# Recurrent step rebuilt: the h·wh product as three-way bf16 splits in its own PSUM banks, merged r/z banks, five-slot memory scan and a new state layout

A Trainium2 kernel in Tile, reviewed for correctness before it was run.

## The reference

~~~python
import numpy as np
import jax
import jax.numpy as jnp
def _softmax(x, axis=-1):
    return jax.nn.softmax(x, axis=axis)
def _gelu(x):
    return jax.nn.gelu(x, approximate=True)
def _silu(x):
    return jax.nn.silu(x)
def _sigmoid(x):
    return jax.nn.sigmoid(x)
def _layernorm(x, axis=-1, eps=1e-05):
    m = jnp.mean(x, axis=axis, keepdims=True)
    v = jnp.var(x, axis=axis, keepdims=True)
    return (x - m) / jnp.sqrt(v + eps)
def _scatter_add(tgt, idx, src, axis=0):
    return tgt.at[idx].add(src)
def _segment_sum(src, seg, n):
    return jax.ops.segment_sum(src, seg, n)
kernel_name = 'mk_cond_resid_d1_seqx_r2_0a40cd'
def setup_inputs(seed: int=0):
    np.random.seed(seed)
    _w = jnp.asarray
    def _rec_inputs():
        import jax
        import jax.numpy as jnp
        _rk = jax.random.key(seed)
        x = -0.000125 + 0.9999 * jax.random.normal(jax.random.fold_in(_rk, 1), (8, 512, 512), jnp.float32)
        _lenS = 512 - jax.random.randint(jax.random.fold_in(_rk, 7), (8,), 0, max(1, 512 // 4) + 1, jnp.int32)
        _lenS2 = 512 - jax.random.randint(jax.random.fold_in(_rk, 8), (8,), 0, max(1, 512 // 4) + 1, jnp.int32)
        cond_1024 = -0.00493535 + 1.00056 * jax.random.normal(jax.random.fold_in(_rk, 11), (8, 512), jnp.float32)
        return (x, cond_1024)
    x, cond_1024 = _rec_inputs()
    def _L0_cond_setup():
        import jax, jax.numpy as jnp
        import numpy as np
        INPUT_DIM = 512
        LATENT_DIM = 512
        key = jax.random.key(seed)
        ks = jax.random.split(key, 8)
        B, T = (64, 256)
        concat_dim = INPUT_DIM + LATENT_DIM
        s = lambda fan_in: 1.0 / np.sqrt(fan_in)
        return {'x': jax.random.normal(ks[0], (B, T, INPUT_DIM), dtype=jnp.float32), 'h0': jax.random.normal(ks[1], (B, LATENT_DIM), dtype=jnp.float32), 'w_W': jax.random.uniform(ks[2], (concat_dim, 2 * LATENT_DIM), jnp.float32, -s(concat_dim), s(concat_dim)), 'w_b': jax.random.uniform(ks[3], (2 * LATENT_DIM,), jnp.float32, -s(concat_dim), s(concat_dim)), 'wx_W': jax.random.uniform(ks[4], (INPUT_DIM, LATENT_DIM), jnp.float32, -s(INPUT_DIM), s(INPUT_DIM)), 'wx_b': jax.random.uniform(ks[5], (LATENT_DIM,), jnp.float32, -s(INPUT_DIM), s(INPUT_DIM)), 'wh_W': jax.random.uniform(ks[6], (LATENT_DIM, LATENT_DIM), jnp.float32, -s(LATENT_DIM), s(LATENT_DIM)), 'wh_b': jax.random.uniform(ks[7], (LATENT_DIM,), jnp.float32, -s(LATENT_DIM), s(LATENT_DIM))}
    _L0_cond_all = _L0_cond_setup()
    _L0_cond_in = {k: v for k, v in _L0_cond_all.items() if k in ('w_W', 'w_b', 'wx_W', 'wx_b', 'wh_W', 'wh_b')}
    del _L0_cond_all
    return {'x': x, 'cond_1024': cond_1024, 'L0_cond_w_W': _L0_cond_in['w_W'], 'L0_cond_w_b': _L0_cond_in['w_b'], 'L0_cond_wx_W': _L0_cond_in['wx_W'], 'L0_cond_wx_b': _L0_cond_in['wx_b'], 'L0_cond_wh_W': _L0_cond_in['wh_W'], 'L0_cond_wh_b': _L0_cond_in['wh_b']}
def reference(x, cond_1024, L0_cond_w_W, L0_cond_w_b, L0_cond_wx_W, L0_cond_wx_b, L0_cond_wh_W, L0_cond_wh_b):
    import jax
    import jax.numpy as jnp
    def _L0_cond_ref(x, h0, w_W, w_b, wx_W, wx_b, wh_W, wh_b):
        import jax, jax.numpy as jnp
        import numpy as np
        INPUT_DIM = 512
        LATENT_DIM = 512
        xT = jnp.swapaxes(x, 0, 1)
        def step(h, x_t):
            fused = jax.nn.sigmoid(jnp.concatenate([x_t, h], axis=-1) @ w_W + w_b)
            hidden_state, output_state = jnp.split(fused, 2, axis=-1)
            memory_state = x_t @ wx_W + wx_b + hidden_state * (h @ wh_W + wh_b)
            h_new = output_state * h + (1.0 - output_state) * jnp.tanh(memory_state)
            return (h_new, h_new)
        _, hs = jax.lax.scan(step, h0, xT)
        return jnp.swapaxes(hs, 0, 1)
    x = x + _L0_cond_ref(x, cond_1024, L0_cond_w_W, L0_cond_w_b, L0_cond_wx_W, L0_cond_wx_b, L0_cond_wh_W, L0_cond_wh_b)
    return x
_drawn_inputs = setup_inputs
def setup_inputs(seed=0):
    import zlib
    import numpy as np
    out = dict(_drawn_inputs(seed))
    spreads = {}
    factors = {'L0_cond_w_b': 25.789, 'L0_cond_wx_b': 2.765, 'L0_cond_wh_b': 5.617}
    for name, (base, spread) in spreads.items():
        noise = np.random.default_rng([zlib.crc32(name.encode()), seed]).standard_normal(out[name].shape)
        drawn = base * np.exp(spread * noise) if base else spread * noise
        out[name] = jnp.asarray(drawn.astype(out[name].dtype))
    for name, factor in factors.items():
        out[name] = (out[name] * factor).astype(out[name].dtype)
    return out
~~~

## The kernel before

This version passed the check below.

~~~python
from contextlib import ExitStack
import concourse.bass as bass
import concourse.tile as tile
from concourse import mybir
from concourse._compat import with_exitstack
F32 = mybir.dt.float32
BF16 = mybir.dt.bfloat16
AF = mybir.ActivationFunctionType
ALU = mybir.AluOpType
PSUM = bass.MemoryType.PSUM
P = 128
NQ = 4
GS = 4
B = 8
HU = 64
DVE_FILL = 23
IDLE = 3
LAST = 4
SYNC = mybir.DependencyInfo(mybir.DependencyClass.Sync, mybir.DependencyReason.DATA)
ORDER = "A0 B0 A1 A2 A3 B1 B2 B3 C0 C1 C2 C3"
FIRST = "A0 x A1 x A2 x A3 B0 B1 B2 B3 C0 C1 C2 C3"
BANKS = {"A": 192, "B": 128, "C": 64}
HALF = 192
AL, BE = (0, slice(64, 256)), (0, slice(256, 448))
GA, DE = (1, slice(64, 256)), (1, slice(256, 448))
XP = {"A": slice(0, 192), "X": slice(192, 320), "C": slice(320, 384), "B": slice(384, 512)}
@with_exitstack
def tile_cond_rnn_residual(
    ctx: ExitStack,
    tc: tile.TileContext,
    x: bass.AP,
    xh: bass.AP,
    wx_d: bass.AP,
    wa_d: bass.AP,
    wb_d: bass.AP,
    wb3_d: bass.AP,
    bias_d: bass.AP,
    out: bass.AP,
    TC: int,
):
    nc = tc.nc
    NCH = x.shape[0]
    T = NCH * TC
    NG = T // GS
    const = ctx.enter_context(tc.tile_pool(name="const", bufs=1))
    xin_p = ctx.enter_context(tc.tile_pool(name="xin", bufs=4))
    out_p = ctx.enter_context(tc.tile_pool(name="outp", bufs=3))
    work = ctx.enter_context(tc.tile_pool(name="work", bufs=4))
    psum = ctx.enter_context(tc.tile_pool(name="psum", bufs=1, space=PSUM))
    xins = {}
    NX = NQ * TC * B // 2
    head = const.tile([P, NX + NQ * B], F32, name="head")
    nc.scalar.dma_start(out=head, in_=xh)
    hin = head[:, NX:].rearrange("p (k b) -> p k b", k=NQ)
    def load_x(c, half=slice(0, 2)):
        if c < NCH:
            if c not in xins:
                xins[c] = xin_p.tile([P, 2, NQ, TC * B // 2], F32, tag="xin", name=f"xin_{c}")
            nc.sync.dma_start(
                out=xins[c][:, half], in_=x[c].rearrange("p (e k n) -> p e k n", e=2, k=NQ)[:, half]
            )
    def x_of(c, k, t, n):
        e, t = divmod(t, TC // 2)
        if c == 0 and e == 0:
            first = head[:, :NX].rearrange("p (k n) -> p k n", k=NQ)
            return first[:, k, t * B : (t + n) * B]
        return xins[c][:, e, k, t * B : (t + n) * B]
    rows4 = const.tile([P, 512], F32, name="rows4")
    nc.vector.memset(rows4, 0.0)
    nc.scalar.dma_start(out=rows4[0:128:32], in_=bias_d)
    wx = const.tile([P, NQ, NQ, 384], F32, name="wx")
    for k in range(NQ):
        nc.sync.dma_start(out=wx[:, k], in_=wx_d[k])
    wa = const.tile([P, NQ, NQ, 192], F32, name="wa")
    for k in range(NQ):
        nc.sync.dma_start(out=wa[:, k], in_=wa_d[k])
    wb = const.tile([P, NQ, NQ, 192], F32, name="wb")
    nc.sync.dma_start(out=wb[:, :3], in_=wb_d)
    nc.sync.dma_start(out=wb[:, 3], in_=wb3_d)
    def wh(bank, k, j):
        return wa[:, k, j] if bank == "A" else wb[:, k, j, {"C": slice(0, 64), "B": slice(64, 192)}[bank]]
    load_x(0, 1)
    def pair(n, name, rows, slots):
        return const.tile([P, 2, rows, slots], F32, name=name).rearrange("p c n s -> p n c s")
    NH = 2 * GS
    hT = [[pair(n, f"hT{n}{i}", 32, 3) for i in range(NH)] for n in "AB"]
    md0 = [[pair(n, f"md0{n}{i}", 32, 2) for i in range(2)] for n in "AB"]
    md1 = [[pair(n, f"md1{n}{i}", 32, 2) for i in range(2)] for n in "AB"]
    hd0 = [[pair(n, f"hd0{n}{i}", B, 3) for i in range(2)] for n in "AB"]
    zeros = const.tile([P, 512], F32, name="zeros")
    nc.vector.memset(zeros, 0.0)
    none = const.tile([P, 128], BF16, name="none")
    nc.vector.memset(none, 0.0)
    ones = const.tile([P, NQ, 32], F32, name="ones")
    nc.vector.memset(ones, 0.0)
    for j in range(NQ):
        nc.vector.memset(ones[32 * j : 32 * j + 1, j], 1.0)
    nc.scalar.activation(const.tile([P, 1], F32, name="table"), zeros[:, :1], AF.Sigmoid)
    for n, t_ in enumerate(hd0[0] + hd0[1] + md0[0] + md0[1] + hT[0] + hT[1]):
        (nc.vector if n < DVE_FILL else nc.gpsimd).memset(t_, 0.0)
    for t_ in hd0[0] + hd0[1]:
        nc.gpsimd.memset(t_[:, :, :, 1], -1.0)
    idle = const.tile([P, IDLE], F32, name="idle")
    tw = [const.tile([P, 2, NQ, HALF], F32, name=f"tw{n}") for n in range(4)]
    sx = [[const.tile([P, 2, GS * B], F32, name=f"sx{n}{q}") for q in range(2)] for n in range(4)]
    step_bias = const.tile([P, HALF], F32, name="stepbias")
    even = const.tile([P, 256], F32, name="even")
    odd = [const.tile([P, 256], F32, name=f"odd{q}") for q in range(2)]
    both = const.tile([P, HALF], F32, name="both")
    def state(hf, i, slot=2):
        s = i % GS
        return hT[hf][i % NH][:, B * s : B * s + B, :, slot]
    ctx.enter_context(tc.manual_schedule())
    banks = [
        {n: psum.tile([P, w], F32, name=f"{n}{q}") for n, w in BANKS.items()}
        for q in range(2)
    ]
    xps = [psum.tile([P, 512], F32, name=f"xp{q}") for q in range(2)]
    def mm(out_, lhsT, rhs, start=False):
        nc.tensor.matmul(
            out_, lhsT, rhs, start=start, stop=False, skip_group_check=True
        )
    for t_ in list(banks[0].values()) + list(banks[1].values()):
        mm(t_, none, none[:, :1].broadcast_to([P, t_.shape[1]]), start=True)
    def warm():
        mm(xps[1], zeros[:, :128], zeros)
    mm(xps[1], zeros[:, :128], zeros, start=True)
    warm()
    mm(xps[0], ones.rearrange("p j m -> p (j m)"), rows4, start=True)
    bias = const.tile([P, 512], F32, name="bias")
    nc.vector.tensor_copy(bias, xps[0])
    for hf in range(2):
        for slot in (0, 2):
            nc.vector.tensor_copy(
                state(hf, 0, slot), hin[:, 2 * hf : 2 * hf + 2].rearrange("p c b -> p b c")
            )
    turn = [0]
    written = {}
    def act(key, out_, in_, func, **kw):
        inst = nc.scalar.activation(out_, in_, func, **kw).ins
        if key in written:
            tc.declare_no_dep(inst, written[key], reason="ordered through VectorE")
        written[key] = inst
        return inst
    def seed(g):
        nc.scalar.copy(xps[g % 2], bias)
    def prefill(g):
        c, t0 = divmod(g * GS, TC)
        for k in range(NQ):
            for j in range(NQ):
                mm(
                    xps[g % 2][32 * j : 32 * j + 32, 64:448],
                    x_of(c, k, t0, GS),
                    wx[:, k, j, :],
                )
            yield
    def late(g):
        if g == 0:
            return xps[0][:, 256:512]
        return even if g % 2 == 0 else odd[g // 2 % 2]
    def part(g, c0, c1):
        return late(g)[:, c0 - 256 : c1 - 256] if c0 >= 256 else xps[g % 2][:, c0:c1]
    def spread(g, names):
        for n in names:
            nc.scalar.copy(banks[g % 2][n], part(g, XP[n].start, XP[n].stop))
    def turn_x(g, e):
        c0 = XP["X"].start + 32 * e
        nc.vector.transpose(md1[e // 2][g % 2][:, :, e % 2, 1], part(g, c0, c0 + 32))
    def reg(r):
        return xps[r[0]][:, r[1]]
    def wx_of(kh, ch):
        return wx[:, 2 * kh : 2 * kh + 2, :, HALF * ch : HALF * ch + HALF]
    def x_half(o, n, kh):
        return x_of(o // 2, slice(2 * kh, 2 * kh + 2), 8 * (o % 2) + GS * n, GS)
    def weight_sum(n, k=slice(0, 2), j=None):
        a, b = [
            (wx_of(0, 1), wx_of(0, 0)),
            (wx_of(1, 1), tw[0]),
            (wx_of(1, 1), wx_of(0, 1)),
            (wx_of(1, 0), tw[1]),
        ][n]
        at = (slice(0, P), k, slice(0, NQ) if j is None else slice(2 * j, 2 * j + 2))
        nc.vector.tensor_tensor(tw[n][at], a[at], b[at], ALU.subtract)
    def x_sum(o, n):
        t_ = [q[o % 2] for q in sx]
        a, b, op = [
            (x_half(o, 1, 0), x_half(o, 1, 1), ALU.add),
            (t_[0], x_half(o, 0, 0), ALU.subtract),
            (x_half(o, 0, 0), x_half(o, 1, 0), ALU.subtract),
            (x_half(o, 0, 1), t_[1], ALU.subtract),
        ][n]
        nc.gpsimd.tensor_tensor(t_[n], a, b, op)
    def products(o):
        t_ = [q[o % 2] for q in sx]
        for to, lhs, rhs in (
            (AL, x_half(o, 0, 0), wx_of(0, 0)),
            (DE, t_[0], tw[0]),
            (BE, t_[1], tw[1]),
            (AL, x_half(o, 0, 1), wx_of(1, 0)),
            (GA, t_[2], tw[2]),
            (BE, t_[3], wx_of(1, 1)),
            (GA, x_half(o, 1, 1), tw[3]),
        ):
            for k in range(2):
                for j in range(NQ):
                    mm(reg(to)[32 * j : 32 * j + 32], lhs[:, k], rhs[:, k, j])
                    yield
    def take(it, n=None):
        while n is None or n > 0:
            if next(it, it) is it:
                return
            n = None if n is None else n - 1
    def x_side():
        for o in range(2, NG // 2):
            yield from products(o)
    seed(1)
    take(prefill(0))
    warm()
    later = x_side()
    first = {g: prefill(g) for g in (1, 2, 3)}
    weight_sum(0)
    weight_sum(2)
    spread(0, "BCA")
    for e in range(NQ):
        turn_x(0, e)
    pool_done = {}
    for i in range(T):
        g, s = divmod(i, GS)
        c, t = divmod(i, TC)
        ps = banks[g % 2]
        if t == 0 and c > 0:
            load_x(c + 3)
        if t == 0:
            ot = out_p.tile([P, TC, NQ, B], F32, tag="ot", name=f"ot_{c}")
        for n in (ORDER if i else FIRST).split():
            if n == "x":
                take(first[1], 1)
                continue
            bank, k = n[0], int(n[1])
            hs = hT[k // 2][i % NH][:, :, k % 2, 2]
            for j in range(NQ):
                j = (j + turn[0]) % NQ
                to = ps[bank] if i or bank != "A" else xps[0][:, XP["A"]]
                mm(to[32 * j : 32 * j + 32, :], hs, wh(bank, k, j))
        if i < 5:
            take(first[(i + 3) // 2], 2)
        else:
            take(later, 7)
            turn[0] += 7
        rows = slice(B * s, B * s + B)
        def scan(c_, out_, d0, d1):
            return nc.vector.tensor_tensor_scan(
                *[t_[:, :, c_].rearrange("p n c s -> p (n c s)") for t_ in (out_, d0, d1)],
                0.0,
                ALU.mult,
                ALU.add,
            ).ins
        pa = ps["A"] if i else xps[0][:, XP["A"]]
        raw = {
            "h": (pa[:, :HU], ps["B"][:, HU:]),
            "z": (pa[:, HU : 2 * HU], ps["C"]),
            "r": (pa[:, 2 * HU :], ps["B"][:, :HU]),
        }
        def turned(n, hf):
            t_ = work.tile([P, 2, 32], F32, tag=f"t{n}{hf}", name=f"t{n}{hf}_{i}")
            inst = nc.vector.transpose(t_.rearrange("p c n -> p (c n)"), raw[n][hf]).ins
            return t_[:, :, rows], inst
        r_done = [None, None]
        h_done = [None, None]
        def turn_r(hf):
            tr, _ = turned("r", hf)
            r_done[hf] = act(
                ("r", hf, g % 2, s),
                md0[hf][g % 2][:, rows, :, 1].rearrange("p n c -> p c n"),
                tr,
                AF.Sigmoid,
            )
        def turn_h(hf):
            inst = nc.vector.transpose(
                md1[hf][g % 2][:, :, :, 0].rearrange("p n c -> p c n"), raw["h"][hf]
            ).ins
            h_done[hf] = inst
            if hf == 0 and i + 1 - NH in pool_done:
                tc.add_manual_dep(inst, pool_done[i + 1 - NH].name, SYNC)
        def turn_z(hf):
            tz, _ = turned("z", hf)
            if hf == 0:
                inst = nc.vector.memset(idle[:, IDLE - 1 :], 0.0).ins
                tc.add_manual_dep(inst, h_done[0].name, SYNC)
            act(
                ("zc", hf, i % 2),
                hd0[hf][i % 2][:, :, :, 2].rearrange("p n c -> p c n"),
                tz,
                AF.Sigmoid,
                scale=-1.0,
            )
        ms = [
            work.tile([P, 2, B, 2], F32, tag=f"m{hf}", name=f"m{hf}_{i}").rearrange("p c n s -> p n c s")
            for hf in range(2)
        ]
        def memory(hf, q):
            c_ = slice(q, q + 1)
            scan(c_, ms[hf], md0[hf][g % 2][:, rows], md1[hf][g % 2][:, rows])
            act(("n", hf, q, i % NH), state(hf, i, 1)[:, :, c_], ms[hf][:, :, c_, 1], AF.Tanh)
        def update(hf, q):
            s1 = (i + 1) % GS
            new = hT[hf][(i + 1) % NH][:, B * s1 : B * s1 + B]
            return scan(slice(q, q + 1), new, hd0[hf][i % 2], hT[hf][i % NH][:, rows])
        turn_r(0)
        turn_h(0)
        turn_z(0)
        memory(0, 0)
        memory(0, 1)
        turn_r(1)
        turn_h(1)
        update(0, 0)
        turn_z(1)
        tc.add_manual_dep(update(0, 1), r_done[1].name, SYNC)
        if i == 0:
            seed(2)
        if i == T - 1:
            nc.gpsimd.tensor_tensor(
                ot[:, t, :2, :].rearrange("p c n -> p n c"),
                x_of(c, slice(0, 2), t, 1).rearrange("p c n -> p n c"),
                state(0, T),
                ALU.add,
            )
        memory(1, 0)
        memory(1, 1)
        update(1, 0)
        update(1, 1)
        for hf in range(2):
            act(("h", hf, (i + 1) % NH), state(hf, i + 1, 0), state(hf, i + 1), AF.Copy)
        if i < 3:
            load_x(i + 1)
        o, u = divmod(i, 2 * GS)
        nxt, two = o + 1 < NG // 2, o + 2 < NG // 2
        if i == 0:
            nc.scalar.copy(odd[0], xps[1][:, 256:512])
            spread(1, "A")
            turn_x(1, 0)
        ahead = 2 * o + (1 if u < 3 else 2 if u < 7 else 3)
        if ahead < NG:
            turn_x(ahead, (u + 1) % GS)
        if u == 0:
            spread(2 * o + 1, "B")
            if o and nxt:
                nc.scalar.copy(reg(GA), reg(BE))
        elif u == 1:
            spread(2 * o + 1, "C")
        elif u == 2 and o == 0:
            seed(3)
            nc.scalar.copy(even, xps[0][:, 256:512])
        elif u == 2 and nxt:
            last = odd[(o + 1) % 2][:, :HALF]
            nc.vector.tensor_tensor(last, reg(GA), both, ALU.add)
        elif u == 3 and nxt:
            if o:
                nc.vector.tensor_tensor(even[:, :HALF], reg(BE), both, ALU.add)
            spread(2 * o + 2, "A")
        elif u == 4 and nxt:
            if o == 0:
                nc.scalar.copy(odd[1], xps[1][:, 256:512])
            spread(2 * o + 2, "B")
            if two:
                nc.scalar.copy(reg(AL), bias[:, AL[1]])
                x_sum(o + 2, 0)
        elif u == 5 and nxt:
            spread(2 * o + 2, "C")
            if two:
                nc.scalar.copy(reg(DE), step_bias)
                x_sum(o + 2, 1)
        elif u == 6 and two:
            nc.scalar.copy(reg(BE), reg(AL))
            x_sum(o + 2, 2)
        elif u == 7 and nxt:
            spread(2 * o + 3, "A")
            if two:
                nc.scalar.copy(both, reg(DE))
                x_sum(o + 2, 3)
        if 1 <= i < 9:
            weight_sum(1 if i < 5 else 3, *divmod((i - 1) % 4, 2))
        if i == 4:
            nc.gpsimd.tensor_tensor(step_bias, bias[:, BE[1]], bias[:, AL[1]], ALU.subtract)
        for n in range(IDLE - 1):
            nc.vector.memset(idle[:, n : n + 1], 0.0)
        def add(hf, engine):
            return engine.tensor_tensor(
                ot[:, t, 2 * hf : 2 * hf + 2, :].rearrange("p c n -> p n c"),
                x_of(c, slice(2 * hf, 2 * hf + 2), t, 1).rearrange("p c n -> p n c"),
                state(hf, i + 1),
                ALU.add,
            ).ins
        def store(t0):
            n = NQ * B
            nc.sync.dma_start(
                out=out[c][:, n * t0 : n * (t + 1)],
                in_=ot[:, t0 : t + 1].rearrange("p t k b -> p (t k b)"),
            )
        if i == T - 1:
            add(1, nc.vector)
            store(TC - LAST)
            continue
        for hf in (1, 0):
            pool_done[i + 1] = add(hf, nc.gpsimd)
        if c == NCH - 1:
            if t == TC - LAST - 1:
                store(0)
        elif t == TC - 1:
            store(0)
            xins.pop(c)
_OUTS = [((8, 512, 512), "float32")]
def kernel(**inputs):
    import numpy as _np
    import concourse.bacc as _bacc
    import concourse.tile as _tile
    from concourse import mybir as _mybir
    from concourse.bass_utils import run_bass_kernel_spmd as _run
    f = {k: _np.ascontiguousarray(v) for k, v in inputs.items()}
    x = f["x"]
    Bn, T, D = x.shape
    TC = 16
    NCH = T // TC
    c_ = _np.ascontiguousarray
    def units(a):
        a = a.reshape((4, 4, 32) + a.shape[1:])
        a = _np.moveaxis(a, 1, 2)
        return a.reshape((128, 4) + a.shape[3:])
    w, wxm, whm = f["L0_cond_w_W"], f["L0_cond_wx_W"], f["L0_cond_wh_W"]
    wb_, wxb, whb = f["L0_cond_w_b"], f["L0_cond_wx_b"], f["L0_cond_wh_b"]
    def quads(a):
        return a.reshape(-1, 4, 128)
    def cat(*parts):
        return _np.concatenate([quads(a)[:, :, u] for a, u in parts], 2)
    half_a, half_b, both = slice(0, 64), slice(64, 128), slice(0, 128)
    r, z = w[:, :512], w[:, 512:]
    def chunks(a):
        return c_(units(a).swapaxes(0, 1))
    wx_d = chunks(cat((z[:D], half_a), (r[:D], half_a), (wxm, both), (z[:D], half_b), (r[:D], half_b)))
    wa_d = chunks(cat((whm, half_a), (z[D:], half_a), (r[D:], half_a)))
    wb = units(cat((z[D:], half_b), (r[D:], half_b), (whm, half_b)))
    wb_d, wb3_d = c_(wb[:, :3]), c_(wb[:, 3])
    rb, zb = wb_[:512], wb_[512:]
    bias_d = c_(
        cat((whb, half_a), (zb, half_a), (rb, half_a), (wxb, both), (zb, half_b), (rb, half_b), (whb, half_b))[0]
    )
    xd = units(_np.moveaxis(x, 2, 0))
    xd = xd.reshape(128, 4, Bn, NCH, 2, TC // 2).transpose(3, 0, 4, 1, 5, 2)
    xd = c_(xd).reshape(NCH, 128, 4 * TC * Bn)
    h0 = units(f["cond_1024"].T).reshape(128, 4 * Bn)
    xh_d = c_(_np.concatenate([xd[0, :, : 2 * TC * Bn], h0], 1))
    nc = _bacc.Bacc("TRN2", target_bir_lowering=False, num_devices=1)
    arrays, args = {}, []
    for name, a in (
        ("x", xd), ("xh", xh_d), ("wx", wx_d), ("wa", wa_d), ("wb", wb_d), ("wb3", wb3_d), ("bias", bias_d),
    ):
        arrays[f"in_{name}_dram"] = a
        args.append(
            nc.dram_tensor(f"in_{name}_dram", a.shape, _mybir.dt.from_np(a.dtype), kind="ExternalInput").ap()
        )
    args.append(nc.dram_tensor("out_0_dram", xd.shape, _mybir.dt.float32, kind="ExternalOutput").ap())
    with _tile.TileContext(nc) as tc:
        tile_cond_rnn_residual(tc, *args, TC)
    o = _run(nc, [arrays], core_ids=[0]).results[0]["out_0_dram"]
    o = o.reshape(NCH, 4, 32, TC, 4, Bn).transpose(5, 0, 3, 1, 4, 2)
    return c_(o).reshape(Bn, T, D)
~~~

## The change

The change takes the `h @ wh_W` product out of the slow fp32 matmuls. The state and `wh` are each split into three bf16 pieces, and all nine piece products go through bf16 matmuls into two dedicated PSUM banks. Rows 24 to 31 of each quadrant in those banks hold the bias permanently, so one transpose delivers three partial sums and the bias to a five-slot scan that adds them, multiplies by r and adds the x term. The r and z gates now share one 128-column bank per half, so each half needs a single gate transpose, and the idle VectorE fillers and the third bank disappear.

~~~diff
--- before.py
+++ after.py
@@ -12,29 +12,28 @@
 NQ = 4
 GS = 4
 B = 8
 HU = 64
-DVE_FILL = 23
-IDLE = 3
+DVE_FILL = 24
 LAST = 4
 SYNC = mybir.DependencyInfo(mybir.DependencyClass.Sync, mybir.DependencyReason.DATA)
-ORDER = "A0 B0 A1 A2 A3 B1 B2 B3 C0 C1 C2 C3"
-FIRST = "A0 x A1 x A2 x A3 B0 B1 B2 B3 C0 C1 C2 C3"
-BANKS = {"A": 192, "B": 128, "C": 64}
+ORDER = "A0 B0 A1 B1 A2 A3 a0 a1 a2 a3 B2 B3 b0 b1 b2 b3"
+FIRST = "a0 a1 a2 a3 b0 b1 b2 b3 A0 x A1 x A2 x A3 B0 B1 B2 B3"
+ROWS = 96
+NE = 5
 HALF = 192
 AL, BE = (0, slice(64, 256)), (0, slice(256, 448))
 GA, DE = (1, slice(64, 256)), (1, slice(256, 448))
-XP = {"A": slice(0, 192), "X": slice(192, 320), "C": slice(320, 384), "B": slice(384, 512)}
+XP = {"A": slice(64, 192), "X": slice(192, 320), "B": slice(320, 448)}
 @with_exitstack
 def tile_cond_rnn_residual(
     ctx: ExitStack,
     tc: tile.TileContext,
     x: bass.AP,
     xh: bass.AP,
     wx_d: bass.AP,
-    wa_d: bass.AP,
-    wb_d: bass.AP,
-    wb3_d: bass.AP,
+    wh_d: bass.AP,
+    wrz_d: bass.AP,
     bias_d: bass.AP,
     out: bass.AP,
     TC: int,
 ):
@@ -70,24 +69,25 @@
     nc.scalar.dma_start(out=rows4[0:128:32], in_=bias_d)
     wx = const.tile([P, NQ, NQ, 384], F32, name="wx")
     for k in range(NQ):
         nc.sync.dma_start(out=wx[:, k], in_=wx_d[k])
-    wa = const.tile([P, NQ, NQ, 192], F32, name="wa")
+    whole = const.tile([P, NQ, NQ, 128], F32, name="whole")
     for k in range(NQ):
-        nc.sync.dma_start(out=wa[:, k], in_=wa_d[k])
-    wb = const.tile([P, NQ, NQ, 192], F32, name="wb")
-    nc.sync.dma_start(out=wb[:, :3], in_=wb_d)
-    nc.sync.dma_start(out=wb[:, 3], in_=wb3_d)
-    def wh(bank, k, j):
-        return wa[:, k, j] if bank == "A" else wb[:, k, j, {"C": slice(0, 64), "B": slice(64, 192)}[bank]]
+        nc.sync.dma_start(out=whole[:, k], in_=wh_d[k])
+    wrz = const.tile([P, NQ, NQ, 256], F32, name="wrz")
+    for k in range(NQ):
+        nc.sync.dma_start(out=wrz[:, k], in_=wrz_d[k])
+    parts = const.tile([P, NQ, 3, NQ, 128], BF16, name="parts")
     load_x(0, 1)
-    def pair(n, name, rows, slots):
-        return const.tile([P, 2, rows, slots], F32, name=name).rearrange("p c n s -> p n c s")
     NH = 2 * GS
-    hT = [[pair(n, f"hT{n}{i}", 32, 3) for i in range(NH)] for n in "AB"]
-    md0 = [[pair(n, f"md0{n}{i}", 32, 2) for i in range(2)] for n in "AB"]
-    md1 = [[pair(n, f"md1{n}{i}", 32, 2) for i in range(2)] for n in "AB"]
-    hd0 = [[pair(n, f"hd0{n}{i}", B, 3) for i in range(2)] for n in "AB"]
+    hT = [[const.tile([P, 2, ROWS, 3], F32, name=f"hT{n}{i}") for i in range(NH)] for n in "AB"]
+    def upper(t_):
+        flat = t_.rearrange("p c r s -> p (c r s)").bitcast(BF16)
+        return flat.rearrange("p (c r s e) -> p c r s e", c=2, r=ROWS, s=3)[:, :, :, :, 1]
+    hi = [[upper(t_) for t_ in ts] for ts in hT]
+    md0 = [[const.tile([P, GS, 2, B, NE], F32, name=f"md0{n}{i}") for i in range(2)] for n in "AB"]
+    md1 = [[const.tile([P, GS, 2, B, NE], F32, name=f"md1{n}{i}") for i in range(2)] for n in "AB"]
+    hd0 = [[const.tile([P, 2, B, 3], F32, name=f"hd0{n}{i}") for i in range(2)] for n in "AB"]
     zeros = const.tile([P, 512], F32, name="zeros")
     nc.vector.memset(zeros, 0.0)
     none = const.tile([P, 128], BF16, name="none")
     nc.vector.memset(none, 0.0)
@@ -95,27 +95,42 @@
     nc.vector.memset(ones, 0.0)
     for j in range(NQ):
         nc.vector.memset(ones[32 * j : 32 * j + 1, j], 1.0)
     nc.scalar.activation(const.tile([P, 1], F32, name="table"), zeros[:, :1], AF.Sigmoid)
-    for n, t_ in enumerate(hd0[0] + hd0[1] + md0[0] + md0[1] + hT[0] + hT[1]):
+    for n, t_ in enumerate(hd0[0] + hd0[1] + [t_[:, :, :32] for t_ in hT[0] + hT[1]]):
         (nc.vector if n < DVE_FILL else nc.gpsimd).memset(t_, 0.0)
     for t_ in hd0[0] + hd0[1]:
         nc.gpsimd.memset(t_[:, :, :, 1], -1.0)
-    idle = const.tile([P, IDLE], F32, name="idle")
+    for t_ in md0[0] + md0[1]:
+        nc.gpsimd.memset(t_, 1.0)
+        nc.gpsimd.memset(t_[:, :, :, :, 0], 0.0)
     tw = [const.tile([P, 2, NQ, HALF], F32, name=f"tw{n}") for n in range(4)]
     sx = [[const.tile([P, 2, GS * B], F32, name=f"sx{n}{q}") for q in range(2)] for n in range(4)]
     step_bias = const.tile([P, HALF], F32, name="stepbias")
     even = const.tile([P, 256], F32, name="even")
     odd = [const.tile([P, 256], F32, name=f"odd{q}") for q in range(2)]
     both = const.tile([P, HALF], F32, name="both")
     def state(hf, i, slot=2):
         s = i % GS
-        return hT[hf][i % NH][:, B * s : B * s + B, :, slot]
+        return hT[hf][i % NH][:, :, B * s : B * s + B, slot]
+    def part_of(hf, i, n, of=hT):
+        s = B * (i % GS) + 32 + B * n
+        return of[hf][i % NH][:, :, s : s + B, 0]
+    def split(hf, i):
+        s = B * (i % GS)
+        nc.vector.tensor_tensor(
+            part_of(hf, i, 1), state(hf, i), hi[hf][i % NH][:, :, s : s + B, 2], ALU.subtract
+        )
+        nc.vector.tensor_tensor(
+            part_of(hf, i, 2), part_of(hf, i, 1), part_of(hf, i, 1, hi), ALU.subtract
+        )
+    def copies_of(hf, i):
+        s = B * (i % GS)
+        to = hT[hf][i % NH].rearrange("p c (d r) s -> p d c r s", r=32)[:, :2, :, s : s + B, 0]
+        return to, state(hf, i).rearrange("p (o c) b -> p o c b", o=1).broadcast_to([P, 2, 2, B])
     ctx.enter_context(tc.manual_schedule())
-    banks = [
-        {n: psum.tile([P, w], F32, name=f"{n}{q}") for n, w in BANKS.items()}
-        for q in range(2)
-    ]
+    banks = [{n: psum.tile([P, 128], F32, name=f"{n}{q}") for n in "AB"} for q in range(2)]
+    hps = [psum.tile([P, HU], F32, name=f"hh{n}") for n in "AB"]
     xps = [psum.tile([P, 512], F32, name=f"xp{q}") for q in range(2)]
     def mm(out_, lhsT, rhs, start=False):
         nc.tensor.matmul(
             out_, lhsT, rhs, start=start, stop=False, skip_group_check=True
@@ -128,13 +143,18 @@
     warm()
     mm(xps[0], ones.rearrange("p j m -> p (j m)"), rows4, start=True)
     bias = const.tile([P, 512], F32, name="bias")
     nc.vector.tensor_copy(bias, xps[0])
-    for hf in range(2):
-        for slot in (0, 2):
-            nc.vector.tensor_copy(
-                state(hf, 0, slot), hin[:, 2 * hf : 2 * hf + 2].rearrange("p c b -> p b c")
-            )
+    for hf, c0 in ((0, 0), (1, 448)):
+        nc.vector.tensor_copy(hps[hf], bias[:, c0 : c0 + HU])
+        nc.vector.tensor_copy(state(hf, 0), hin[:, 2 * hf : 2 * hf + 2])
+        nc.scalar.activation(*copies_of(hf, 0), AF.Copy)
+        split(hf, 0)
+    for k in range(NQ):
+        nc.scalar.copy(parts[:, k, 0], whole[:, k])
+        nc.vector.tensor_tensor(whole[:, k], whole[:, k], parts[:, k, 0], ALU.subtract)
+        nc.scalar.copy(parts[:, k, 1], whole[:, k])
+        nc.vector.tensor_tensor(parts[:, k, 2], whole[:, k], parts[:, k, 1], ALU.subtract)
     turn = [0]
     written = {}
     def act(key, out_, in_, func, **kw):
         inst = nc.scalar.activation(out_, in_, func, **kw).ins
@@ -164,9 +184,9 @@
         for n in names:
             nc.scalar.copy(banks[g % 2][n], part(g, XP[n].start, XP[n].stop))
     def turn_x(g, e):
         c0 = XP["X"].start + 32 * e
-        nc.vector.transpose(md1[e // 2][g % 2][:, :, e % 2, 1], part(g, c0, c0 + 32))
+        nc.vector.transpose(md1[e // 2][g % 2][:, :, e % 2, :, NE - 1], part(g, c0, c0 + 32))
     def reg(r):
         return xps[r[0]][:, r[1]]
     def wx_of(kh, ch):
         return wx[:, 2 * kh : 2 * kh + 2, :, HALF * ch : HALF * ch + HALF]
@@ -219,9 +239,9 @@
     later = x_side()
     first = {g: prefill(g) for g in (1, 2, 3)}
     weight_sum(0)
     weight_sum(2)
-    spread(0, "BCA")
+    spread(0, "BA")
     for e in range(NQ):
         turn_x(0, e)
     pool_done = {}
     for i in range(T):
@@ -236,102 +256,89 @@
             if n == "x":
                 take(first[1], 1)
                 continue
             bank, k = n[0], int(n[1])
-            hs = hT[k // 2][i % NH][:, :, k % 2, 2]
-            for j in range(NQ):
-                j = (j + turn[0]) % NQ
-                to = ps[bank] if i or bank != "A" else xps[0][:, XP["A"]]
-                mm(to[32 * j : 32 * j + 32, :], hs, wh(bank, k, j))
+            hf = "ABab".index(bank) % 2
+            if bank in "AB":
+                hs = hT[k // 2][i % NH][:, k % 2, :32, 2]
+                to = ps[bank] if i or hf else xps[0][:, XP["A"]]
+                for j in range(NQ):
+                    j = (j + turn[0]) % NQ
+                    mm(to[32 * j : 32 * j + 32], hs, wrz[:, k, j, 128 * hf : 128 * hf + 128])
+                continue
+            hs = hi[k // 2][i % NH][:, k % 2, 32 + B * s : 56 + B * s, 0]
+            for q in range(3):
+                for j in range(NQ):
+                    j = (j + turn[0]) % NQ
+                    mm(
+                        hps[hf][32 * j : 32 * j + 24],
+                        hs,
+                        parts[:, k, q, j, HU * hf : HU * hf + HU],
+                        start=(k == 0 and q == 0),
+                    )
         if i < 5:
             take(first[(i + 3) // 2], 2)
         else:
             take(later, 7)
             turn[0] += 7
         rows = slice(B * s, B * s + B)
-        def scan(c_, out_, d0, d1):
-            return nc.vector.tensor_tensor_scan(
-                *[t_[:, :, c_].rearrange("p n c s -> p (n c s)") for t_ in (out_, d0, d1)],
-                0.0,
-                ALU.mult,
-                ALU.add,
-            ).ins
-        pa = ps["A"] if i else xps[0][:, XP["A"]]
-        raw = {
-            "h": (pa[:, :HU], ps["B"][:, HU:]),
-            "z": (pa[:, HU : 2 * HU], ps["C"]),
-            "r": (pa[:, 2 * HU :], ps["B"][:, :HU]),
-        }
-        def turned(n, hf):
-            t_ = work.tile([P, 2, 32], F32, tag=f"t{n}{hf}", name=f"t{n}{hf}_{i}")
-            inst = nc.vector.transpose(t_.rearrange("p c n -> p (c n)"), raw[n][hf]).ins
-            return t_[:, :, rows], inst
-        r_done = [None, None]
-        h_done = [None, None]
-        def turn_r(hf):
-            tr, _ = turned("r", hf)
-            r_done[hf] = act(
-                ("r", hf, g % 2, s),
-                md0[hf][g % 2][:, rows, :, 1].rearrange("p n c -> p c n"),
-                tr,
-                AF.Sigmoid,
-            )
-        def turn_h(hf):
-            inst = nc.vector.transpose(
-                md1[hf][g % 2][:, :, :, 0].rearrange("p n c -> p c n"), raw["h"][hf]
-            ).ins
-            h_done[hf] = inst
+        def scan(out_, d0, d1):
+            return nc.vector.tensor_tensor_scan(out_, d0, d1, 0.0, ALU.mult, ALU.add).ins
+        rz = (ps["A"] if i else xps[0][:, XP["A"]], ps["B"])
+        def turn_rz(hf):
+            t_ = work.tile([P, 2, 2, 32], F32, tag=f"rz{hf}", name=f"rz{hf}_{i}")
+            inst = nc.vector.transpose(t_.rearrange("p g c n -> p (g c n)"), rz[hf]).ins
             if hf == 0 and i + 1 - NH in pool_done:
                 tc.add_manual_dep(inst, pool_done[i + 1 - NH].name, SYNC)
-        def turn_z(hf):
-            tz, _ = turned("z", hf)
-            if hf == 0:
-                inst = nc.vector.memset(idle[:, IDLE - 1 :], 0.0).ins
-                tc.add_manual_dep(inst, h_done[0].name, SYNC)
-            act(
-                ("zc", hf, i % 2),
-                hd0[hf][i % 2][:, :, :, 2].rearrange("p n c -> p c n"),
-                tz,
-                AF.Sigmoid,
-                scale=-1.0,
+            return t_
+        def gates(hf, t_):
+            act(("r", hf, g % 2, s), md0[hf][g % 2][:, s, :, :, NE - 1], t_[:, 1, :, rows], AF.Sigmoid)
+            act(("zc", hf, i % 2), hd0[hf][i % 2][:, :, :, 2], t_[:, 0, :, rows], AF.Sigmoid, scale=-1.0)
+        def turn_h(hf):
+            nc.vector.transpose(
+                md1[hf][g % 2][:, s].rearrange("p c b e -> p c e b")[:, :, :4], hps[hf]
             )
-        ms = [
-            work.tile([P, 2, B, 2], F32, tag=f"m{hf}", name=f"m{hf}_{i}").rearrange("p c n s -> p n c s")
-            for hf in range(2)
-        ]
-        def memory(hf, q):
-            c_ = slice(q, q + 1)
-            scan(c_, ms[hf], md0[hf][g % 2][:, rows], md1[hf][g % 2][:, rows])
-            act(("n", hf, q, i % NH), state(hf, i, 1)[:, :, c_], ms[hf][:, :, c_, 1], AF.Tanh)
-        def update(hf, q):
-            s1 = (i + 1) % GS
-            new = hT[hf][(i + 1) % NH][:, B * s1 : B * s1 + B]
-            return scan(slice(q, q + 1), new, hd0[hf][i % 2], hT[hf][i % NH][:, rows])
-        turn_r(0)
+        def memory(hf):
+            m = work.tile([P, 2, B, NE], F32, tag=f"m{hf}", name=f"m{hf}_{i}")
+            scan(*[t_.rearrange("p c b e -> p (c b e)") for t_ in (m, md0[hf][g % 2][:, s], md1[hf][g % 2][:, s])])
+            act(("n", hf, i % NH), state(hf, i, 1), m[:, :, :, NE - 1], AF.Tanh)
+        def update(hf):
+            s1 = B * ((i + 1) % GS)
+            for q in range(2):
+                scan(
+                    *[
+                        t_.rearrange("p b e -> p (b e)")
+                        for t_ in (
+                            hT[hf][(i + 1) % NH][:, q, s1 : s1 + B],
+                            hd0[hf][i % 2][:, q],
+                            hT[hf][i % NH][:, q, rows],
+                        )
+                    ]
+                )
+        gates(0, turn_rz(0))
         turn_h(0)
-        turn_z(0)
-        memory(0, 0)
-        memory(0, 1)
-        turn_r(1)
+        memory(0)
+        gates(1, turn_rz(1))
         turn_h(1)
-        update(0, 0)
-        turn_z(1)
-        tc.add_manual_dep(update(0, 1), r_done[1].name, SYNC)
+        update(0)
+        if i < T - 1:
+            act(("h", 0, (i + 1) % NH), *copies_of(0, i + 1), AF.Copy)
         if i == 0:
             seed(2)
         if i == T - 1:
             nc.gpsimd.tensor_tensor(
-                ot[:, t, :2, :].rearrange("p c n -> p n c"),
-                x_of(c, slice(0, 2), t, 1).rearrange("p c n -> p n c"),
+                ot[:, t, :2, :],
+                x_of(c, slice(0, 2), t, 1),
                 state(0, T),
                 ALU.add,
             )
-        memory(1, 0)
-        memory(1, 1)
-        update(1, 0)
-        update(1, 1)
-        for hf in range(2):
-            act(("h", hf, (i + 1) % NH), state(hf, i + 1, 0), state(hf, i + 1), AF.Copy)
+        memory(1)
+        if i < T - 1:
+            split(0, i + 1)
+        update(1)
+        if i < T - 1:
+            act(("h", 1, (i + 1) % NH), *copies_of(1, i + 1), AF.Copy)
+            split(1, i + 1)
         if i < 3:
             load_x(i + 1)
         o, u = divmod(i, 2 * GS)
         nxt, two = o + 1 < NG // 2, o + 2 < NG // 2
@@ -345,10 +352,8 @@
         if u == 0:
             spread(2 * o + 1, "B")
             if o and nxt:
                 nc.scalar.copy(reg(GA), reg(BE))
-        elif u == 1:
-            spread(2 * o + 1, "C")
         elif u == 2 and o == 0:
             seed(3)
             nc.scalar.copy(even, xps[0][:, 256:512])
         elif u == 2 and nxt:
@@ -365,9 +370,9 @@
             if two:
                 nc.scalar.copy(reg(AL), bias[:, AL[1]])
                 x_sum(o + 2, 0)
         elif u == 5 and nxt:
-            spread(2 * o + 2, "C")
+            pass
             if two:
                 nc.scalar.copy(reg(DE), step_bias)
                 x_sum(o + 2, 1)
         elif u == 6 and two:
@@ -381,14 +386,12 @@
         if 1 <= i < 9:
             weight_sum(1 if i < 5 else 3, *divmod((i - 1) % 4, 2))
         if i == 4:
             nc.gpsimd.tensor_tensor(step_bias, bias[:, BE[1]], bias[:, AL[1]], ALU.subtract)
-        for n in range(IDLE - 1):
-            nc.vector.memset(idle[:, n : n + 1], 0.0)
         def add(hf, engine):
             return engine.tensor_tensor(
-                ot[:, t, 2 * hf : 2 * hf + 2, :].rearrange("p c n -> p n c"),
-                x_of(c, slice(2 * hf, 2 * hf + 2), t, 1).rearrange("p c n -> p n c"),
+                ot[:, t, 2 * hf : 2 * hf + 2, :],
+                x_of(c, slice(2 * hf, 2 * hf + 2), t, 1),
                 state(hf, i + 1),
                 ALU.add,
             ).ins
         def store(t0):
@@ -436,11 +439,10 @@
     r, z = w[:, :512], w[:, 512:]
     def chunks(a):
         return c_(units(a).swapaxes(0, 1))
     wx_d = chunks(cat((z[:D], half_a), (r[:D], half_a), (wxm, both), (z[:D], half_b), (r[:D], half_b)))
-    wa_d = chunks(cat((whm, half_a), (z[D:], half_a), (r[D:], half_a)))
-    wb = units(cat((z[D:], half_b), (r[D:], half_b), (whm, half_b)))
-    wb_d, wb3_d = c_(wb[:, :3]), c_(wb[:, 3])
+    wh_d = chunks(quads(whm))
+    wrz_d = chunks(cat((z[D:], half_a), (r[D:], half_a), (z[D:], half_b), (r[D:], half_b)))
     rb, zb = wb_[:512], wb_[512:]
     bias_d = c_(
         cat((whb, half_a), (zb, half_a), (rb, half_a), (wxb, both), (zb, half_b), (rb, half_b), (whb, half_b))[0]
     )
@@ -451,9 +453,9 @@
     xh_d = c_(_np.concatenate([xd[0, :, : 2 * TC * Bn], h0], 1))
     nc = _bacc.Bacc("TRN2", target_bir_lowering=False, num_devices=1)
     arrays, args = {}, []
     for name, a in (
-        ("x", xd), ("xh", xh_d), ("wx", wx_d), ("wa", wa_d), ("wb", wb_d), ("wb3", wb3_d), ("bias", bias_d),
+        ("x", xd), ("xh", xh_d), ("wx", wx_d), ("wh", wh_d), ("wrz", wrz_d), ("bias", bias_d),
     ):
         arrays[f"in_{name}_dram"] = a
         args.append(
             nc.dram_tensor(f"in_{name}_dram", a.shape, _mybir.dt.from_np(a.dtype), kind="ExternalInput").ap()
~~~

## The check

The check is the build for the chip, then a run in the instruction-level simulator with its race detector on. The run must end, and the outputs must be finite and agree with the reference within bounds. The ways it can end:

A. it passes
B. a data race: two accesses to the same memory (SBUF, PSUM or DRAM) that nothing orders, a PSUM bank conflict among them
C. a semaphore race: a wait that different increments can meet, or an increment or clear that is not ordered with a wait and can change what the wait sees
D. deadlock or hang: instructions wait on each other for ever, whether the build finds the cycle, the simulator stops, or the run times out
E. NaN or inf turns up in an output or on the way
F. wrong values: finite, but they differ from the reference by more than the check allows
G. a read of memory that was never written or still holds another tile's data, or an access out of bounds
H. the build refuses the kernel: no space, an operand or instruction that the hardware rules do not allow, or a check of the builder such as low-precision accumulation
I. the chip stops the program with an error

## The review, before the run

**`hps` (most novel, least trusted).** VectorE fills both tiles once with `nc.vector.tensor_copy(hps[hf], bias[:, c0 : c0 + HU])`. PE then writes only `hps[hf][32 * j : 32 * j + 24]`, so rows 24–31 keep the bias.
- `start=(k == 0 and q == 0)` fires once per quadrant per step. `a0` precedes `a1..a3` and `b0` precedes `b1..b3` in both ORDER and FIRST.
- The PSUM page says a start clears bits, not data, over the bank and only the quadrants written. The start for j=1 therefore spares j=0's sums, and the bias stays readable.
- If the simulator cleared bits over all 128 partitions, q=1 would overwrite three quadrants and the values would be wrong.
- The next step's PE write is a tracked WAR on `turn_h`. It is also ordered through `update`, which follows both `turn_h` calls on VectorE.

**Split of h.** `upper` picks bf16 element 1 of each word, which is the high half.
- Truncation leaves 16 significant bits, then 8, so three pieces hold all 24.
- Part rows are 32+8s to 56+8s, at most 80 of 96.
- Part 0 comes from `copies_of` (d=1), parts 1 and 2 from `split`. All 24 rows are written before PE reads them, and rows 80–95 are never read.
- The RAW from the fp32 writes to the bf16 views depends on the tracker following `bitcast`. This is the second doubtful place.

**Scan.** md1 slots are hi, mid, lo, bias and x; md0 slots are 0, 1, 1, 1 and r. The result is r·(sum+bias)+x.
- The transpose column is 32c+8n+b, which matches the `p c e b` view with e<4.
- `turn_x` fills slot 4 for all four steps as [4,8]. md1 needs no memset because all five slots are written before each read.
- The transpose outputs now have up to three free dimensions with an inner run of 8. Shapes already differed between input and output before, so a refusal is unlikely.

**State update.** Slots h, tanh, h against 0, −1, 1−z give h+(1−z)(n−h). Row blocks flatten to 24 contiguous elements. hT rows 0–31 are zeroed: 20 tiles with those of `hd0`, against `DVE_FILL = 24`, so all on VectorE. Tile n always serves s = n%4, so the other rows stay zero.

**`declare_no_dep` keys.** Each repeated ScalarE write is separated from the earlier one by a VectorE read and a later VectorE producer.
- "h" at i and i−8 is separated by `update` at i−7 and at i.
- "n", "r" and "zc" are separated by their scans.
- PE reads of part 0 stay tracked and are also ordered through `turn_h`.

**Gate banks.** Columns 64:192 are z_a and r_a, 320:448 are z_b and r_b. `wrz_d` has the same order, and `t_[:, 0]` is z, `t_[:, 1]` is r.
- The opening zero matmul with start sets the written bits over all 128 columns, so seeded sums accumulate.
- The z_b columns now arrive with B at u=0 and u=4. `odd` is ready from the previous octet (or from step 0 or 4), and `even` from u=2 or u=3.
- Step 0 uses `xps[0][:, 64:192]`, and `seed(2)` follows its transpose.

**Pool.** `pool_done[i + 1 - NH]` is the hf=0 add, the later of the two Pool reads. The dependency now sits on `turn_rz(0)`, before both updates. The hf=1 WAR is tracked as well.

**Removed idle memsets.** The `turn_h(0)` to `memory(0)` RAW is now adjacent on VectorE. Automatic dependencies must place that wait; the manual dependency there only moved it earlier.

**Space.** PSUM holds 4+2+2 = 8 banks. SBUF is about 170 KB per partition, including 36 KB for hT and 12 KB for `parts`, under the roughly 208 KiB available.

**Host layout.** `wh_d[k]` is [128,4,128] and `wrz_d[k]` is [128,4,256], matching the destinations. The argument order matches the new signature.

**Deadlock.** All waits point backwards in program order, and work tags have four buffers. PE goes from about 55 to 135 matmuls per step.

**Numerics.** Nine bf16 products with fp32 sums are close to fp32.

Chances: A 74%, B 6%, C 1%, D 3%, E 2%, F 6%, G 2%, H 5%, I 1%.

Forecast: A

## The result

The version passed the check. It also gave the right result on a Trainium2 chip.

## Why

No earlier try and no run with a part left out is shown. The pass and the right chip result decide the outcome, and the mechanisms below are read from the code and a skill page.

**Sums beside a permanent bias.** VectorE writes all of each `hps` tile once, with `nc.vector.tensor_copy(hps[hf], bias[:, c0 : c0 + HU])`. Every later matmul writes only `hps[hf][32 * j : 32 * j + 24]`, so rows 24 to 31 of each quadrant are never an output. The Trainium skill, page "PSUM — Partial Sum Buffer", says that a starting matmul clears written-bits and not data, over the quadrants it writes. It also says that the unwritten partitions of a written quadrant keep their data.

`start=(k == 0 and q == 0)` is therefore issued once per quadrant, bank and step, and the other eleven products of that quadrant add. With `start=(k == 0)` instead, the q=1 and q=2 products of k=0 would each have overwritten the earlier ones. An output of 32 rows would have replaced the bias.

**Reuse of `hps` in the next step.** The `a` and `b` matmuls need `part_of` rows made from `update`. VectorE runs `update(0)` after both `turn_h` calls. The reads of a step therefore precede the next step's writes, even apart from the bank tracking.

**The bf16 pieces.** `upper` takes element 1 of each fp32 word, the high half, and PE reads it in place. `split` subtracts that same truncated value, so the remainders hold 16 and then 8 significant bits, and the three pieces rebuild h for normal values. Element 0 would have fed the low mantissa bits.

PE reads rows 32+8s to 56+8s, at most 80 of 96. `copies_of` writes part 0 and `split` writes parts 1 and 2, which makes exactly those 24 rows. Rows 32 to 95 are not zeroed at the start, so a slice of 32 rows would have read unwritten memory.

PE's view is bf16 and the writes are fp32. The hf=0 pieces have a second path: `A2` comes before `a0` on PE and waits on `update(1)`, which follows `split(0, i + 1)` on VectorE. For the hf=1 pieces made in the loop the code shows nothing but the dependency tracking of that view: the fp32 gate matmuls wait on `update(1)`, which precedes `split(1, i + 1)`. The race detector was on and the run passed, so that edge was made.

**The five-slot scan.** Transposed row 8n+b lands in slot n, so slots 0 to 3 hold three sums and the bias, and slot 4 holds the x term. `md0` is 0, 1, 1, 1, r. Its fill with 1.0, then 0.0 in slot 0, and the sigmoid written to `NE - 1` give r·(sum+bias)+x. The leading 0 also isolates each chain from the one before it.

**Gate banks.** `XP` gives 64:192 and 320:448, and `wrz_d` stacks z then r for both halves. Both match `t_[:, 0]` for z and `t_[:, 1]` for r. After group 0, bank B, which now holds z_b beside r_b, is copied from `even` or `odd`, whose first `HALF` columns stand for columns 256 to 448. Both are filled before the spreads at u=4 and u=0.

Every step after step 0 adds into all 32 rows of the gate banks, so the idle rows of `hs` must be zero. Eight tiles serve four step slots, so a tile always uses the same eight rows. The memset of `t_[:, :, :32]` keeps the rest at zero.

**Not settled.** The evidence does not give the error margin, the time per step, or whether the removed `idle` memsets ever mattered for more than timing.

## On a chip

A simulator pass alone leaves open whether silicon keeps rows 24 to 31 intact and limits a start to the quadrants it writes; the PSUM page reports both as measured on trn2, and this version gave the right result on a Trainium2 chip. Its speed, and whether every repeat on a chip agrees, rest on nothing shown.

## The review in hindsight

The forecast was right. The step that decided it is "The start for j=1 therefore spares j=0's sums, and the bias stays readable", which joined the 24-row output slice to the quadrant rule for starts. The row count "at most 80 of 96" and the slot order of the scan closed the uninitialised-read and wrong-value suspicions with numbers.

Two places were weaker. The bf16 view was left at "depends on the tracker following `bitcast`". The review did not add that, for the hf=1 pieces made in the loop, the code shows no second path that orders `split` before the piece matmuls, so that doubt stayed open until the run.

The transposes were passed with "a refusal is unlikely", which is a likelihood and not a line of code. Its "inner run of 8" is also loose: in the `p c e b` view the last dimension has eight elements with a step of `NE`, five words, so the output is not contiguous.

## What to carry to other kernels

When a matmul output fills only part of a 32-partition quadrant and other rows hold constants, check three things: the output slice never names the constant rows, the start flag is set once per group and quadrant, on the group's first matmul there, and nothing relies on the start clearing data. When one buffer is read through a narrower dtype than it is written with, count the exact rows written against the rows read, and find what orders the two. If automatic tracking is the only thing that does, treat that as the place a run must confirm.
